# Later transposes in the issue order, with matching gather pacing and deferred loading of the MLP constants

A Trainium2 kernel in raw Bass, reviewed for correctness before it was run.

## The reference

~~~python
import numpy as np
import jax
import jax.numpy as jnp
def _softmax(x, axis=-1):
    return jax.nn.softmax(x, axis=axis)
def _gelu(x):
    return jax.nn.gelu(x, approximate=True)
def _silu(x):
    return jax.nn.silu(x)
def _sigmoid(x):
    return jax.nn.sigmoid(x)
def _layernorm(x, axis=-1, eps=1e-05):
    m = jnp.mean(x, axis=axis, keepdims=True)
    v = jnp.var(x, axis=axis, keepdims=True)
    return (x - m) / jnp.sqrt(v + eps)
def _scatter_add(tgt, idx, src, axis=0):
    return tgt.at[idx].add(src)
def _segment_sum(src, seg, n):
    return jax.ops.segment_sum(src, seg, n)
kernel_name = 'mk_dlrm_tower_d1_rec_r8_325c94'
def setup_inputs(seed: int=0):
    np.random.seed(seed)
    _w = jnp.asarray
    def _rec_inputs():
        import jax
        import jax.numpy as jnp
        _tk = jax.random.key(seed)
        dense_ctx = jax.random.normal(jax.random.fold_in(_tk, 190), (2048, 16), jnp.float32)
        ids = jnp.stack([jax.random.randint(jax.random.fold_in(_tk, 200 + f), (2048,), 0, v, jnp.int32) for f, v in enumerate([12500, 1250, 1250, 125000, 1250, 12500, 125000, 1000, 1000, 125000, 12500, 1250, 12500, 1250, 1000, 1250, 1250, 1250, 1250, 1250, 1000, 1000, 1250, 1000, 1250, 12500, 12500, 1250, 1250, 12500, 1250, 1000, 1000, 1000, 1000, 1250, 1250, 1000, 1000, 1250])], axis=1)
        tbl_0 = 0.05 * jax.random.normal(jax.random.fold_in(_tk, 500 + 0), (12500, 64), jnp.float32)
        tbl_1 = 0.05 * jax.random.normal(jax.random.fold_in(_tk, 500 + 1), (1250, 64), jnp.float32)
        tbl_2 = 0.05 * jax.random.normal(jax.random.fold_in(_tk, 500 + 2), (1250, 64), jnp.float32)
        tbl_3 = 0.05 * jax.random.normal(jax.random.fold_in(_tk, 500 + 3), (125000, 64), jnp.float32)
        tbl_4 = 0.05 * jax.random.normal(jax.random.fold_in(_tk, 500 + 4), (1250, 64), jnp.float32)
        tbl_5 = 0.05 * jax.random.normal(jax.random.fold_in(_tk, 500 + 5), (12500, 64), jnp.float32)
        tbl_6 = 0.05 * jax.random.normal(jax.random.fold_in(_tk, 500 + 6), (125000, 64), jnp.float32)
        tbl_7 = 0.05 * jax.random.normal(jax.random.fold_in(_tk, 500 + 7), (1000, 64), jnp.float32)
        tbl_8 = 0.05 * jax.random.normal(jax.random.fold_in(_tk, 500 + 8), (1000, 64), jnp.float32)
        tbl_9 = 0.05 * jax.random.normal(jax.random.fold_in(_tk, 500 + 9), (125000, 64), jnp.float32)
        tbl_10 = 0.05 * jax.random.normal(jax.random.fold_in(_tk, 500 + 10), (12500, 64), jnp.float32)
        tbl_11 = 0.05 * jax.random.normal(jax.random.fold_in(_tk, 500 + 11), (1250, 64), jnp.float32)
        tbl_12 = 0.05 * jax.random.normal(jax.random.fold_in(_tk, 500 + 12), (12500, 64), jnp.float32)
        tbl_13 = 0.05 * jax.random.normal(jax.random.fold_in(_tk, 500 + 13), (1250, 64), jnp.float32)
        tbl_14 = 0.05 * jax.random.normal(jax.random.fold_in(_tk, 500 + 14), (1000, 64), jnp.float32)
        tbl_15 = 0.05 * jax.random.normal(jax.random.fold_in(_tk, 500 + 15), (1250, 64), jnp.float32)
        tbl_16 = 0.05 * jax.random.normal(jax.random.fold_in(_tk, 500 + 16), (1250, 64), jnp.float32)
        tbl_17 = 0.05 * jax.random.normal(jax.random.fold_in(_tk, 500 + 17), (1250, 64), jnp.float32)
        tbl_18 = 0.05 * jax.random.normal(jax.random.fold_in(_tk, 500 + 18), (1250, 64), jnp.float32)
        tbl_19 = 0.05 * jax.random.normal(jax.random.fold_in(_tk, 500 + 19), (1250, 64), jnp.float32)
        tbl_20 = 0.05 * jax.random.normal(jax.random.fold_in(_tk, 500 + 20), (1000, 64), jnp.float32)
        tbl_21 = 0.05 * jax.random.normal(jax.random.fold_in(_tk, 500 + 21), (1000, 64), jnp.float32)
        tbl_22 = 0.05 * jax.random.normal(jax.random.fold_in(_tk, 500 + 22), (1250, 64), jnp.float32)
        tbl_23 = 0.05 * jax.random.normal(jax.random.fold_in(_tk, 500 + 23), (1000, 64), jnp.float32)
        tbl_24 = 0.05 * jax.random.normal(jax.random.fold_in(_tk, 500 + 24), (1250, 64), jnp.float32)
        tbl_25 = 0.05 * jax.random.normal(jax.random.fold_in(_tk, 500 + 25), (12500, 64), jnp.float32)
        tbl_26 = 0.05 * jax.random.normal(jax.random.fold_in(_tk, 500 + 26), (12500, 64), jnp.float32)
        tbl_27 = 0.05 * jax.random.normal(jax.random.fold_in(_tk, 500 + 27), (1250, 64), jnp.float32)
        tbl_28 = 0.05 * jax.random.normal(jax.random.fold_in(_tk, 500 + 28), (1250, 64), jnp.float32)
        tbl_29 = 0.05 * jax.random.normal(jax.random.fold_in(_tk, 500 + 29), (12500, 64), jnp.float32)
        tbl_30 = 0.05 * jax.random.normal(jax.random.fold_in(_tk, 500 + 30), (1250, 64), jnp.float32)
        tbl_31 = 0.05 * jax.random.normal(jax.random.fold_in(_tk, 500 + 31), (1000, 64), jnp.float32)
        tbl_32 = 0.05 * jax.random.normal(jax.random.fold_in(_tk, 500 + 32), (1000, 64), jnp.float32)
        tbl_33 = 0.05 * jax.random.normal(jax.random.fold_in(_tk, 500 + 33), (1000, 64), jnp.float32)
        tbl_34 = 0.05 * jax.random.normal(jax.random.fold_in(_tk, 500 + 34), (1000, 64), jnp.float32)
        tbl_35 = 0.05 * jax.random.normal(jax.random.fold_in(_tk, 500 + 35), (1250, 64), jnp.float32)
        tbl_36 = 0.05 * jax.random.normal(jax.random.fold_in(_tk, 500 + 36), (1250, 64), jnp.float32)
        tbl_37 = 0.05 * jax.random.normal(jax.random.fold_in(_tk, 500 + 37), (1000, 64), jnp.float32)
        tbl_38 = 0.05 * jax.random.normal(jax.random.fold_in(_tk, 500 + 38), (1000, 64), jnp.float32)
        tbl_39 = 0.05 * jax.random.normal(jax.random.fold_in(_tk, 500 + 39), (1250, 64), jnp.float32)
        _rk = jax.random.fold_in(_tk, 7)
        W_top1 = 0.0354441 * jax.random.normal(jax.random.fold_in(_tk, 801), (796, 512), jnp.float32)
        W_top2 = 0.0441942 * jax.random.normal(jax.random.fold_in(_tk, 802), (512, 256), jnp.float32)
        W_top3 = 0.0625 * jax.random.normal(jax.random.fold_in(_tk, 803), (256, 1), jnp.float32)
        b_top1 = jnp.zeros((512,), jnp.float32)
        b_top2 = jnp.zeros((256,), jnp.float32)
        return (dense_ctx, ids, tbl_0, tbl_1, tbl_2, tbl_3, tbl_4, tbl_5, tbl_6, tbl_7, tbl_8, tbl_9, tbl_10, tbl_11, tbl_12, tbl_13, tbl_14, tbl_15, tbl_16, tbl_17, tbl_18, tbl_19, tbl_20, tbl_21, tbl_22, tbl_23, tbl_24, tbl_25, tbl_26, tbl_27, tbl_28, tbl_29, tbl_30, tbl_31, tbl_32, tbl_33, tbl_34, tbl_35, tbl_36, tbl_37, tbl_38, tbl_39, W_top1, b_top1, W_top2, b_top2, W_top3)
    dense_ctx, ids, tbl_0, tbl_1, tbl_2, tbl_3, tbl_4, tbl_5, tbl_6, tbl_7, tbl_8, tbl_9, tbl_10, tbl_11, tbl_12, tbl_13, tbl_14, tbl_15, tbl_16, tbl_17, tbl_18, tbl_19, tbl_20, tbl_21, tbl_22, tbl_23, tbl_24, tbl_25, tbl_26, tbl_27, tbl_28, tbl_29, tbl_30, tbl_31, tbl_32, tbl_33, tbl_34, tbl_35, tbl_36, tbl_37, tbl_38, tbl_39, W_top1, b_top1, W_top2, b_top2, W_top3 = _rec_inputs()
    def _L0_rec_setup():
        import jax, jax.numpy as jnp
        import numpy as np
        def _pair_indices(num_fields):
            i_idx, j_idx = np.triu_indices(num_fields, k=1)
            return (jnp.asarray(i_idx), jnp.asarray(j_idx))
        key = jax.random.key(seed)
        k1, k2 = jax.random.split(key)
        B, F, D = (256, 40, 64)
        P = F * (F - 1) // 2
        x = jax.random.normal(k1, (B, F, D), dtype=jnp.float32)
        W = jax.random.normal(k2, (P, D, D), dtype=jnp.float32) * (1.0 / np.sqrt(D))
        return {'x': x, 'W': W}
    _L0_rec_all = _L0_rec_setup()
    _L0_rec_in = {k: v for k, v in _L0_rec_all.items() if k in ('W',)}
    del _L0_rec_all
    return {'dense_ctx': dense_ctx, 'ids': ids, 'tbl_0': tbl_0, 'tbl_1': tbl_1, 'tbl_2': tbl_2, 'tbl_3': tbl_3, 'tbl_4': tbl_4, 'tbl_5': tbl_5, 'tbl_6': tbl_6, 'tbl_7': tbl_7, 'tbl_8': tbl_8, 'tbl_9': tbl_9, 'tbl_10': tbl_10, 'tbl_11': tbl_11, 'tbl_12': tbl_12, 'tbl_13': tbl_13, 'tbl_14': tbl_14, 'tbl_15': tbl_15, 'tbl_16': tbl_16, 'tbl_17': tbl_17, 'tbl_18': tbl_18, 'tbl_19': tbl_19, 'tbl_20': tbl_20, 'tbl_21': tbl_21, 'tbl_22': tbl_22, 'tbl_23': tbl_23, 'tbl_24': tbl_24, 'tbl_25': tbl_25, 'tbl_26': tbl_26, 'tbl_27': tbl_27, 'tbl_28': tbl_28, 'tbl_29': tbl_29, 'tbl_30': tbl_30, 'tbl_31': tbl_31, 'tbl_32': tbl_32, 'tbl_33': tbl_33, 'tbl_34': tbl_34, 'tbl_35': tbl_35, 'tbl_36': tbl_36, 'tbl_37': tbl_37, 'tbl_38': tbl_38, 'tbl_39': tbl_39, 'W_top1': W_top1, 'b_top1': b_top1, 'W_top2': W_top2, 'b_top2': b_top2, 'W_top3': W_top3, 'L0_rec_W': _L0_rec_in['W']}
def reference(dense_ctx, ids, tbl_0, tbl_1, tbl_2, tbl_3, tbl_4, tbl_5, tbl_6, tbl_7, tbl_8, tbl_9, tbl_10, tbl_11, tbl_12, tbl_13, tbl_14, tbl_15, tbl_16, tbl_17, tbl_18, tbl_19, tbl_20, tbl_21, tbl_22, tbl_23, tbl_24, tbl_25, tbl_26, tbl_27, tbl_28, tbl_29, tbl_30, tbl_31, tbl_32, tbl_33, tbl_34, tbl_35, tbl_36, tbl_37, tbl_38, tbl_39, W_top1, b_top1, W_top2, b_top2, W_top3, L0_rec_W):
    import jax
    import jax.numpy as jnp
    def _L0_rec_ref(x, W):
        import jax, jax.numpy as jnp
        import numpy as np
        def _pair_indices(num_fields):
            i_idx, j_idx = np.triu_indices(num_fields, k=1)
            return (jnp.asarray(i_idx), jnp.asarray(j_idx))
        B, F, D = x.shape
        i_idx, j_idx = _pair_indices(F)
        vi = x[:, i_idx, :]
        vj = x[:, j_idx, :]
        viW = jnp.einsum('bpd,pde->bpe', vi, W)
        out = jnp.einsum('bpe,bpe->bp', viW, vj)
        return out
    e = jnp.stack([tbl_0[ids[:, 0]], tbl_1[ids[:, 1]], tbl_2[ids[:, 2]], tbl_3[ids[:, 3]], tbl_4[ids[:, 4]], tbl_5[ids[:, 5]], tbl_6[ids[:, 6]], tbl_7[ids[:, 7]], tbl_8[ids[:, 8]], tbl_9[ids[:, 9]], tbl_10[ids[:, 10]], tbl_11[ids[:, 11]], tbl_12[ids[:, 12]], tbl_13[ids[:, 13]], tbl_14[ids[:, 14]], tbl_15[ids[:, 15]], tbl_16[ids[:, 16]], tbl_17[ids[:, 17]], tbl_18[ids[:, 18]], tbl_19[ids[:, 19]], tbl_20[ids[:, 20]], tbl_21[ids[:, 21]], tbl_22[ids[:, 22]], tbl_23[ids[:, 23]], tbl_24[ids[:, 24]], tbl_25[ids[:, 25]], tbl_26[ids[:, 26]], tbl_27[ids[:, 27]], tbl_28[ids[:, 28]], tbl_29[ids[:, 29]], tbl_30[ids[:, 30]], tbl_31[ids[:, 31]], tbl_32[ids[:, 32]], tbl_33[ids[:, 33]], tbl_34[ids[:, 34]], tbl_35[ids[:, 35]], tbl_36[ids[:, 36]], tbl_37[ids[:, 37]], tbl_38[ids[:, 38]], tbl_39[ids[:, 39]]], axis=1)
    z = _L0_rec_ref(e, L0_rec_W)
    z = z.reshape(z.shape[0], -1)
    h = jnp.concatenate([z, dense_ctx], axis=1)
    h = jnp.maximum(h @ W_top1 + b_top1, 0.0)
    h = jnp.maximum(h @ W_top2 + b_top2, 0.0)
    y = h @ W_top3
    return y
_drawn_inputs = setup_inputs
def setup_inputs(seed=0):
    import zlib
    import numpy as np
    out = dict(_drawn_inputs(seed))
    spreads = {'b_top1': (0.0, 0.1), 'b_top2': (0.0, 0.1)}
    factors = {}
    for name, (base, spread) in spreads.items():
        noise = np.random.default_rng([zlib.crc32(name.encode()), seed]).standard_normal(out[name].shape)
        drawn = base * np.exp(spread * noise) if base else spread * noise
        out[name] = jnp.asarray(drawn.astype(out[name].dtype))
    for name, factor in factors.items():
        out[name] = (out[name] * factor).astype(out[name].dtype)
    return out
~~~

## The kernel before

This version passed the check below.

~~~python
import concourse.bass as bass
import concourse.mybir as mybir
import numpy as np
from contextlib import ExitStack
B, F, D, DENSE = 2048, 40, 64, 16
N1, N2 = 512, 256
P128 = 128
GROUPS = 2
GB = B // GROUPS
HALF = 512
CHUNKS = GB // HALF
TILES = GB // P128
PAIRS = F // 2
def block_list():
    out = []
    for k in reversed(range(PAIRS)):
        for i in (2 * k + 1, 2 * k):
            out += [(i, jp) for jp in range(PAIRS - 1, k, -1)]
        out.append((2 * k, k))
    return out
BLOCKS = block_list()
NB = len(BLOCKS)
QUADS = NB // 4
ZQ = 16
ZT = -(-QUADS // ZQ)
DENSE_ROW = 16
W_COLS = 2 * D
LOAD_BLOCKS = 8
FIELDS = F - 1
START = {}
for _n, (_i, _jp) in enumerate(BLOCKS):
    START.setdefault(_i, _n)
COUNT = {i: sum(1 for a, _ in BLOCKS if a == i) for i in START}
def z_place(n, half):
    q, strip = n // 4, n % 4
    return 32 * strip + 2 * (q % ZQ) + half, q // ZQ
U_SLOTS, P_SLOTS, WF_SLOTS, WQ_SLOTS = 3, 8, 2, 3
MLP_STEPS = N1 // P128 + N2 // P128 + 1
def tr_at(r):
    return (r - 1) ** 2 if r >= 2 else -6 + 2 * r
def pe_order():
    steps = []
    for g in range(GROUPS):
        for r in range(PAIRS):
            at = tr_at(r)
            steps.append((g * NB + at - 0.5, ("tr", g, r)))
        for n in range(NB):
            steps.append((g * NB + n, ("main", g, n)))
        for q in range(QUADS):
            at = g * NB + 4 * q + 5.2
            steps.append((min(at, g * NB + NB - 0.6), ("red", g, q)))
        for m in range(MLP_STEPS):
            steps.append((g * NB + NB - 0.55 + 0.001 * m, ("mlp", g, m)))
    return [s for _, s in sorted(steps, key=lambda x: x[0])]
PE_STEPS = pe_order()
U_USES = [s for s in PE_STEPS if s[0] != "red"]
U_AT = {s: k for k, s in enumerate(U_USES)}
def field_seq(g, f):
    return g * FIELDS + (FIELDS - 1 - f)
def hi_key(g, f):
    if f >= FIELDS - 2 and (g or f == FIELDS - 1):
        return g * NB - 0.57 + 0.001 * (FIELDS - 1 - f)
    return g * NB + START[f + 1] + min(0.5 * COUNT[f + 1], 3.0) + 0.1
def act_order():
    steps = []
    for g in range(GROUPS):
        for r in range(PAIRS):
            at = tr_at(r)
            steps.append((g * NB + at - 0.4, ("v", g, r)))
        for f in range(FIELDS):
            steps.append((hi_key(g, f), ("hi", g, f)))
        for q in range(QUADS):
            first = g == 0 and q < WQ_SLOTS
            steps.append((-20 + q if first else g * NB + 4 * q - 8, ("wh", g, q)))
        for t in range(ZT):
            q = min(ZQ * (t + 1), QUADS) - 1
            steps.append((min(g * NB + 4 * q + 5.5, g * NB + NB - 0.58), ("z", g, t)))
        for m in range(MLP_STEPS):
            steps.append((g * NB + NB - 0.55 + 0.001 * m, ("mlp", g, m)))
    return [s for _, s in sorted(steps, key=lambda x: x[0])]
def dve_order():
    steps = []
    for g in range(GROUPS):
        for n in range(NB):
            steps.append((g * NB + n, ("mul", g, n)))
        for f in range(FIELDS):
            steps.append((max(hi_key(g, f) + 0.05, g * NB - 0.01) - 0.00001 * f, ("lo", g, f)))
    return [s for _, s in sorted(steps, key=lambda x: x[0])]
def sp_order():
    steps = []
    for g in range(GROUPS):
        for r in range(PAIRS):
            before = tr_at(r - 1) if r else -8
            steps.append((g * NB + max(before + 0.3, tr_at(r) - 8), ("nat", g, r)))
        for f in range(FIELDS):
            if f >= FIELDS - 2:
                at = g * NB + tr_at(PAIRS - 1 - f // 2) + 0.7 - 0.001 * f
            else:
                at = max(hi_key(g, f + 2) + 0.07, g * NB + 0.001, g * NB + tr_at(PAIRS - 1 - f // 2) - 0.3)
            steps.append((at - 0.00001 * f, ("dup", g, f)))
        for c in range(NB // LOAD_BLOCKS):
            at = g * NB + LOAD_BLOCKS * c - 19
            steps.append((min(at, -18) if g == 0 and c < 2 else at, ("w", g, c)))
    return [s for _, s in sorted(steps, key=lambda x: x[0])]
AHEAD, PACE = 2.5, 3.9
def pool_order():
    total = GROUPS * PAIRS * TILES * 2
    steps, done = [("wl", w) for w in range(WQ_SLOTS)], 0
    for w in range(WQ_SLOTS, GROUPS * QUADS):
        g, q = divmod(w, QUADS)
        pairs = min((4 * q + 3) ** 0.5 + AHEAD, PAIRS)
        need = min(total, max(int((g * PAIRS + pairs) * TILES * 2) + 4, int(PACE * w)))
        steps += [("gather", x) for x in range(done, need)]
        done = max(done, need)
        steps.append(("wl", w))
    return steps
STAGE_TILES = 4
UNIT = STAGE_TILES * 2
def build(nc, ids, tables, dense_t, w_blocks, w1, b1, w2, b2, w3, y):
    fp32, fp32r, i32 = mybir.dt.float32, mybir.dt.float32r, mybir.dt.int32
    ALU = mybir.AluOpType
    ACT = mybir.ActivationFunctionType
    emb = nc.dram_tensor("emb_scratch", [GROUPS, PAIRS, GB, P128], fp32, kind="Internal").ap()
    ctx = ExitStack()
    with ctx:
        def sb(name, shape, dt=fp32):
            return ctx.enter_context(nc.sbuf_tensor(name, shape, dt))
        def sem(name):
            return ctx.enter_context(nc.semaphore(name))
        V = sb("V", [P128, PAIRS, GB])
        dup = sb("dup", [P128, 2, GB])
        hl = sb("hl", [P128, 2, GB], fp32r)
        wf = sb("wf", [P128, WF_SLOTS, LOAD_BLOCKS * W_COLS])
        wh = sb("wh", [P128, WQ_SLOTS, 4 * W_COLS], fp32r)
        wl = sb("wl", [P128, WQ_SLOTS, 4 * W_COLS], fp32r)
        P = sb("P", [P128, P_SLOTS, GB])
        z = sb("z", [P128, ZT, GB])
        w1s = sb("w1s", [P128, ZT, N1])
        w2s = sb("w2s", [P128, N1 // P128, N2])
        w3s = sb("w3s", [P128, N2 // P128])
        b1s = sb("b1s", [P128, N1 // P128])
        b2s = sb("b2s", [P128, N2 // P128])
        stage = sb("stage", [P128, 2, STAGE_TILES, P128])
        nat = sb("nat", [P128, TILES, P128])
        idx = sb("idx", [P128, GROUPS * TILES, F], i32)
        ident = sb("ident", [P128, P128])
        sel = sb("sel", [P128, 62])
        Ups = ctx.enter_context(nc.psum_tensor("Ups", [P128, U_SLOTS, GB], fp32))
        Zps = ctx.enter_context(nc.psum_tensor("Zps", [P128, GB], fp32))
        consts_loaded = sem("consts_loaded")
        idx_loaded = sem("idx_loaded")
        ident_zeroed = sem("ident_zeroed")
        ident_ready = sem("ident_ready")
        sel_zeroed = sem("sel_zeroed")
        sel_ready = sem("sel_ready")
        gathered = [sem("gathered0"), sem("gathered1")]
        emb_written = [sem("emb_written0"), sem("emb_written1")]
        nat_loaded = sem("nat_loaded")
        dup_loaded = [sem("dup_loaded0"), sem("dup_loaded1")]
        wf_loaded = [sem("wf_loaded0"), sem("wf_loaded1")]
        dense_loaded = sem("dense_loaded")
        tr_done = sem("tr_done")
        main_done = sem("main_done")
        red_done = sem("red_done")
        mlp_done = sem("mlp_done")
        mul_done = sem("mul_done")
        lo_done = sem("lo_done")
        v_done = sem("v_done")
        hi_done = sem("hi_done")
        wh_done = sem("wh_done")
        z_done = sem("z_done")
        mlp_out = sem("mlp_out")
        wl_done = sem("wl_done")
        y_written = sem("y_written")
        block = ctx.enter_context(nc.Block())
        def wait(eng, s, value):
            if value > 0:
                eng.wait_ge(s, value)
        @block.sync
        def _(sp):
            sp.dma_start(idx[:, :, :], ids.rearrange("(t p) f -> p t f", p=P128)).then_inc(idx_loaded, 16)
            for dst, src in (
                (w1s[:, :, :], w1), (w2s[:, :, :], w2.rearrange("(k p) n -> p k n", p=P128)),
                (w3s[:, :], w3),
                (b1s[:, :], b1),
                (b2s[:, :], b2),
            ):
                sp.dma_start(dst, src).then_inc(consts_loaded, 16)
            for kind, g, x in sp_order():
                if kind == "w":
                    c = g * (NB // LOAD_BLOCKS) + x
                    wait(sp, wl_done, 2 * (c - 1))
                    wait(sp, wh_done, 2 * (c - 1))
                    for h in range(2):
                        sp.dma_start(wf[D * h:D * h + D, c % WF_SLOTS, :],
                                     w_blocks[:, x * LOAD_BLOCKS * W_COLS:(x + 1) * LOAD_BLOCKS * W_COLS]
                                     ).then_inc(wf_loaded[c % WF_SLOTS], 16)
                elif kind == "nat":
                    m = g * PAIRS + x
                    wait(sp, tr_done, m)
                    wait(sp, emb_written[0], 16 * (m + 1))
                    wait(sp, emb_written[1], 16 * (m + 1))
                    sp.dma_start(nat[:, :, :], emb[g, x].rearrange("(t p) c -> p t c", p=P128)
                                 ).then_inc(nat_loaded, 16)
                else:
                    s = field_seq(g, x)
                    wait(sp, lo_done, s - 1)
                    wait(sp, v_done, g * PAIRS + PAIRS - x // 2)
                    for h in range(2):
                        sp.dma_start(dup[D * h:D * h + D, s % 2, :],
                                     V[D * (x % 2):D * (x % 2) + D, x // 2, :]).then_inc(dup_loaded[s % 2], 16)
            sp.wait_ge(y_written, 16 * GROUPS)
        @block.gpsimd
        def _(pool):
            pool.memset(ident[:, :], 0.0).then_inc(ident_zeroed, 1)
            pool.wait_ge(ident_zeroed, 1)
            pool.affine_select(out=ident[:, :], in_=ident[:, :], compare_op=ALU.not_equal, fill=1.0, base=0,
                               pattern=[[-1, P128]], channel_multiplier=1).then_inc(ident_ready, 1)
            pool.wait_ge(idx_loaded, 16)
            n_units = GROUPS * PAIRS * 2
            def write_out(u):
                g, rest = divmod(u, PAIRS * 2)
                r, h = divmod(rest, 2)
                pool.wait_ge(gathered[u % 2], 16 * UNIT * (u // 2 + 1))
                rows = slice(h * STAGE_TILES * P128, (h + 1) * STAGE_TILES * P128)
                pool.dma_start(emb[g, r, rows, :].rearrange("(t p) c -> p t c", p=P128), stage[:, u % 2, :, :]
                               ).then_inc(emb_written[u % 2], 16)
            for kind, x in pool_order():
                if kind == "gather":
                    u, k = divmod(x, UNIT)
                    g, rest = divmod(u, PAIRS * 2)
                    r, h = divmod(rest, 2)
                    t, f = k // 2, k % 2
                    if k == 0 and u >= 2:
                        pool.wait_ge(emb_written[u % 2], 16 * (u // 2))
                    field = 2 * (PAIRS - 1 - r) + f
                    tile = g * TILES + h * STAGE_TILES + t
                    pool.indirect_dma_start(
                        out=stage[:, u % 2, t, D * f:D * f + D], out_offset=None, in_=tables[field][:, :],
                        in_offset=bass.IndirectOffsetOnAxis(ap=idx[:, tile, field:field + 1], axis=0),
                    ).then_inc(gathered[u % 2], 16)
                    if k == 3 and u >= 1:
                        write_out(u - 1)
                    if u == n_units - 1 and k == UNIT - 1:
                        write_out(u)
                else:
                    c = x // 2
                    pool.wait_ge(wf_loaded[c % WF_SLOTS], 32 * (c // WF_SLOTS + 1))
                    pool.wait_ge(wh_done, x + 1)
                    wait(pool, main_done, 4 * (x - WQ_SLOTS + 1))
                    half = slice((x % 2) * 4 * W_COLS, (x % 2 + 1) * 4 * W_COLS)
                    pool.tensor_tensor(wl[:, x % WQ_SLOTS, :], wf[:, c % WF_SLOTS, half], wh[:, x % WQ_SLOTS, :],
                                       ALU.subtract).then_inc(wl_done, 1)
        @block.scalar
        def _(act):
            act.wait_ge(consts_loaded, 16 * 5)
            for kind, g, x in act_order():
                if kind == "v":
                    slot = U_AT[("tr", g, x)] % U_SLOTS
                    act.wait_ge(tr_done, g * PAIRS + x + 1)
                    if g:
                        act.wait_ge(mul_done, (g - 1) * NB + NB - PAIRS + x + 1)
                    act.copy(V[:, PAIRS - 1 - x, :], Ups[:, slot, :]).then_inc(v_done, 1)
                elif kind == "hi":
                    s = field_seq(g, x)
                    act.wait_ge(dup_loaded[s % 2], 32 * (s // 2 + 1))
                    if s >= 2:
                        g2, f2 = divmod(s - 2, FIELDS)
                        f2 = FIELDS - 1 - f2
                        act.wait_ge(main_done, g2 * NB + START[f2] + COUNT[f2])
                    act.copy(hl[:, s % 2, :], dup[:, s % 2, :]).then_inc(hi_done, 1)
                elif kind == "wh":
                    w = g * QUADS + x
                    c = w // 2
                    act.wait_ge(wf_loaded[c % WF_SLOTS], 32 * (c // WF_SLOTS + 1))
                    wait(act, main_done, 4 * (w - WQ_SLOTS + 1))
                    wait(act, wl_done, w - WQ_SLOTS + 1)
                    half = slice((w % 2) * 4 * W_COLS, (w % 2 + 1) * 4 * W_COLS)
                    act.copy(wh[:, w % WQ_SLOTS, :], wf[:, c % WF_SLOTS, half]).then_inc(wh_done, 1)
                elif kind == "z":
                    act.wait_ge(red_done, g * QUADS + min(ZQ * (x + 1), QUADS))
                    act.copy(z[:, x, :], Zps[:, :]).then_inc(z_done, 1)
                    if x == ZT - 1:
                        act.wait_ge(z_done, (g + 1) * ZT)
                        act.dma_start(z[DENSE_ROW:DENSE_ROW + DENSE, x, :],
                                      dense_t[:, g * GB:(g + 1) * GB]).then_inc(dense_loaded, 16)
                else:
                    slot = U_AT[("mlp", g, x)] % U_SLOTS
                    act.wait_ge(mlp_done, g * MLP_STEPS + x + 1)
                    if x < 4:
                        act.activation(P[:, x, :], Ups[:, slot, :], ACT.Relu, bias=b1s[:, x:x + 1]
                                       ).then_inc(mlp_out, 1)
                    elif x < 6:
                        act.activation(P[:, x, :], Ups[:, slot, :], ACT.Relu, bias=b2s[:, x - 4:x - 3]
                                       ).then_inc(mlp_out, 1)
                    else:
                        act.copy(P[0:1, 6, :], Ups[0:1, slot, :]).then_inc(mlp_out, 1)
                        act.wait_ge(mlp_out, (g + 1) * MLP_STEPS)
                        act.dma_start(y[g * GB:(g + 1) * GB, :].rearrange("n o -> o n"), P[0:1, 6, :]
                                      ).then_inc(y_written, 16)
        @block.vector
        def _(dve):
            dve.memset(sel[:, :], 0.0).then_inc(sel_zeroed, 1)
            dve.wait_ge(sel_zeroed, 1)
            dve.memset(sel[0:D, 30:31], 1.0).then_inc(sel_ready, 1)
            dve.memset(sel[D:P128, 31:32], 1.0).then_inc(sel_ready, 1)
            for kind, g, x in dve_order():
                if kind == "mul":
                    n = g * NB + x
                    slot = U_AT[("main", g, x)] % U_SLOTS
                    dve.wait_ge(main_done, n + 1)
                    dve.wait_ge(v_done, g * PAIRS + PAIRS - BLOCKS[x][1])
                    wait(dve, red_done, (n - P_SLOTS) // 4 + 1)
                    if g and x < P_SLOTS:
                        dve.wait_ge(y_written, 16 * g)
                        dve.wait_ge(mlp_done, MLP_STEPS * g)
                    dve.tensor_tensor(P[:, n % P_SLOTS, :], Ups[:, slot, :], V[:, BLOCKS[x][1], :], ALU.mult
                                      ).then_inc(mul_done, 1)
                else:
                    s = field_seq(g, x)
                    dve.wait_ge(hi_done, s + 1)
                    dve.tensor_tensor(hl[D:P128, s % 2, :], dup[D:P128, s % 2, :], hl[D:P128, s % 2, :], ALU.subtract
                                      ).then_inc(lo_done, 1)
        @block.tensor
        def _(pe):
            pe.wait_ge(ident_ready, 1)
            pe.wait_ge(sel_ready, 2)
            pe.wait_ge(consts_loaded, 16 * 5)
            def wait_slot(step):
                k = U_AT[step] - U_SLOTS
                if k < 0:
                    return
                kind, g, x = U_USES[k]
                if kind == "main":
                    pe.wait_ge(mul_done, g * NB + x + 1)
                elif kind == "tr":
                    pe.wait_ge(v_done, g * PAIRS + x + 1)
                else:
                    pe.wait_ge(mlp_out, g * MLP_STEPS + x + 1)
            for step in PE_STEPS:
                kind, g, x = step
                if kind != "red":
                    wait_slot(step)
                    slot = U_AT[step] % U_SLOTS
                if kind == "tr":
                    m = g * PAIRS + x
                    pe.wait_ge(nat_loaded, 16 * (m + 1))
                    for t in range(TILES):
                        last = pe.transpose(Ups[:, slot, P128 * t:P128 * (t + 1)], nat[:, t, :], ident[:, :])
                    last.then_inc(tr_done, 1)
                elif kind == "main":
                    i = BLOCKS[x][0]
                    w, s = g * QUADS + x // 4, field_seq(g, i)
                    pe.wait_ge(wh_done, w + 1)
                    pe.wait_ge(wl_done, w + 1)
                    pe.wait_ge(lo_done, s + 1)
                    cols = slice((x % 4) * W_COLS, (x % 4 + 1) * W_COLS)
                    for c in range(CHUNKS):
                        out = Ups[:, slot, HALF * c:HALF * (c + 1)]
                        v = hl[:, s % 2, HALF * c:HALF * (c + 1)]
                        pe.matmul(out, wh[:, w % WQ_SLOTS, cols], v, start=True, stop=False)
                        last = pe.matmul(out, wl[:, w % WQ_SLOTS, cols], v, start=False, stop=True)
                    last.then_inc(main_done, 1)
                elif kind == "red":
                    q = x % ZQ
                    pe.wait_ge(mul_done, g * NB + 4 * x + 4)
                    if q == 0:
                        wait(pe, z_done, g * ZT + x // ZQ)
                    for c in range(CHUNKS):
                        for strip in range(4):
                            n = g * NB + 4 * x + strip
                            last = pe.matmul(Zps[32 * strip:32 * strip + 32, HALF * c:HALF * (c + 1)],
                                             sel[:, 30 - 2 * q:62 - 2 * q],
                                             P[:, n % P_SLOTS, HALF * c:HALF * (c + 1)],
                                             start=q == 0, stop=q == ZQ - 1 or x == QUADS - 1)
                    last.then_inc(red_done, 1)
                elif x < 4:
                    for c in range(CHUNKS):
                        for k in range(ZT):
                            if x == 0 and c == 0 and k >= ZT - 2:
                                pe.wait_ge(z_done, g * ZT + k + 1)
                            if x == 0 and c == 0 and k == ZT - 1:
                                pe.wait_ge(dense_loaded, 16 * (g + 1))
                            last = pe.matmul(Ups[:, slot, HALF * c:HALF * (c + 1)],
                                             w1s[:, k, P128 * x:P128 * (x + 1)], z[:, k, HALF * c:HALF * (c + 1)],
                                             start=k == 0, stop=k == ZT - 1)
                    last.then_inc(mlp_done, 1)
                elif x < 6:
                    m = x - 4
                    for c in range(CHUNKS):
                        for k in range(4):
                            if x == 4 and c == 0:
                                pe.wait_ge(mlp_out, g * MLP_STEPS + k + 1)
                            last = pe.matmul(Ups[:, slot, HALF * c:HALF * (c + 1)],
                                             w2s[:, k, P128 * m:P128 * (m + 1)], P[:, k, HALF * c:HALF * (c + 1)],
                                             start=k == 0, stop=k == 3)
                    last.then_inc(mlp_done, 1)
                else:
                    for c in range(CHUNKS):
                        for k in range(2):
                            if c == 0:
                                pe.wait_ge(mlp_out, g * MLP_STEPS + 5 + k)
                            last = pe.matmul(Ups[0:1, slot, HALF * c:HALF * (c + 1)], w3s[:, k:k + 1],
                                             P[:, 4 + k, HALF * c:HALF * (c + 1)], start=k == 0, stop=k == 1)
                    last.then_inc(mlp_done, 1)
def kernel(**inputs):
    import concourse.bacc as bacc
    from concourse.bass_utils import run_bass_kernel_spmd
    W = np.asarray(inputs["L0_rec_W"])
    first = {}
    for i in range(F):
        first[i] = sum(F - 1 - a for a in range(i))
    wb = np.zeros((D, NB, 2, D), W.dtype)
    for n, (i, jp) in enumerate(BLOCKS):
        for half in range(2):
            j = 2 * jp + half
            if j > i:
                wb[:, n, half, :] = W[first[i] + j - i - 1]
    W1 = np.asarray(inputs["W_top1"])
    w1 = np.zeros((P128, ZT, N1), W1.dtype)
    for n, (i, jp) in enumerate(BLOCKS):
        for half in range(2):
            j = 2 * jp + half
            if j > i:
                row, tile = z_place(n, half)
                w1[row, tile] = W1[first[i] + j - i - 1]
    pairs = F * (F - 1) // 2
    w1[DENSE_ROW:DENSE_ROW + DENSE, ZT - 1] = W1[pairs:]
    arrays = {
        "ids": np.ascontiguousarray(inputs["ids"]),
        "dense_t": np.ascontiguousarray(np.asarray(inputs["dense_ctx"]).T),
        "w_blocks": wb.reshape(D, NB * W_COLS),
        "w1": w1,
        "b1": np.ascontiguousarray(np.asarray(inputs["b_top1"]).reshape(-1, P128).T),
        "w2": np.ascontiguousarray(inputs["W_top2"]),
        "b2": np.ascontiguousarray(np.asarray(inputs["b_top2"]).reshape(-1, P128).T),
        "w3": np.ascontiguousarray(np.asarray(inputs["W_top3"]).reshape(-1, P128).T),
    }
    for f in range(F):
        arrays[f"tbl_{f}"] = np.ascontiguousarray(inputs[f"tbl_{f}"])
    nc = bacc.Bacc("TRN2", target_bir_lowering=False, num_devices=1)
    t = {k: nc.dram_tensor(k, a.shape, mybir.dt.from_np(a.dtype), kind="ExternalInput").ap()
         for k, a in arrays.items()}
    y = nc.dram_tensor("y", [B, 1], mybir.dt.float32, kind="ExternalOutput").ap()
    build(nc, t["ids"], [t[f"tbl_{f}"] for f in range(F)], t["dense_t"], t["w_blocks"], t["w1"], t["b1"],
          t["w2"], t["b2"], t["w3"], y)
    r = run_bass_kernel_spmd(nc, [arrays], core_ids=[0])
    return r.results[0]["y"]
~~~

## The change

The change shortens the start of the kernel and brings embedding data in closer to its use. From round 5 on, `tr_at` places each pair's transpose seven block steps before the first block that needs it, so the gathers get more time, and the Pool order is retuned (`AHEAD`, the square-root offset, one unit of gathers issued first). The MLP weights and biases are no longer loaded at the head of the SP queue. They are issued just before weight chunk 5, and ScalarE and TensorE wait for them only at the first MLP step.

~~~diff
--- before.py
+++ after.py
@@ -36,9 +36,9 @@
     return 32 * strip + 2 * (q % ZQ) + half, q // ZQ
 U_SLOTS, P_SLOTS, WF_SLOTS, WQ_SLOTS = 3, 8, 2, 3
 MLP_STEPS = N1 // P128 + N2 // P128 + 1
 def tr_at(r):
-    return (r - 1) ** 2 if r >= 2 else -6 + 2 * r
+    return max((r - 1) ** 2, r * r - 7) if r >= 2 else -6 + 2 * r
 def pe_order():
     steps = []
     for g in range(GROUPS):
         for r in range(PAIRS):
@@ -101,15 +101,16 @@
         for c in range(NB // LOAD_BLOCKS):
             at = g * NB + LOAD_BLOCKS * c - 19
             steps.append((min(at, -18) if g == 0 and c < 2 else at, ("w", g, c)))
     return [s for _, s in sorted(steps, key=lambda x: x[0])]
-AHEAD, PACE = 2.5, 3.9
+AHEAD, PACE = 1.1, 3.9
 def pool_order():
     total = GROUPS * PAIRS * TILES * 2
-    steps, done = [("wl", w) for w in range(WQ_SLOTS)], 0
+    done = UNIT
+    steps = [("gather", x) for x in range(UNIT)] + [("wl", w) for w in range(WQ_SLOTS)]
     for w in range(WQ_SLOTS, GROUPS * QUADS):
         g, q = divmod(w, QUADS)
-        pairs = min((4 * q + 3) ** 0.5 + AHEAD, PAIRS)
+        pairs = min((4 * q + 9) ** 0.5 + AHEAD, PAIRS)
         need = min(total, max(int((g * PAIRS + pairs) * TILES * 2) + 4, int(PACE * w)))
         steps += [("gather", x) for x in range(done, need)]
         done = max(done, need)
         steps.append(("wl", w))
@@ -178,16 +179,17 @@
                 eng.wait_ge(s, value)
         @block.sync
         def _(sp):
             sp.dma_start(idx[:, :, :], ids.rearrange("(t p) f -> p t f", p=P128)).then_inc(idx_loaded, 16)
-            for dst, src in (
-                (w1s[:, :, :], w1), (w2s[:, :, :], w2.rearrange("(k p) n -> p k n", p=P128)),
-                (w3s[:, :], w3),
-                (b1s[:, :], b1),
-                (b2s[:, :], b2),
-            ):
-                sp.dma_start(dst, src).then_inc(consts_loaded, 16)
             for kind, g, x in sp_order():
+                if (kind, g, x) == ("w", 0, 5):
+                    for dst, src in (
+                        (w1s[:, :, :], w1), (w2s[:, :, :], w2.rearrange("(k p) n -> p k n", p=P128)),
+                        (w3s[:, :], w3),
+                        (b1s[:, :], b1),
+                        (b2s[:, :], b2),
+                    ):
+                        sp.dma_start(dst, src).then_inc(consts_loaded, 16)
                 if kind == "w":
                     c = g * (NB // LOAD_BLOCKS) + x
                     wait(sp, wl_done, 2 * (c - 1))
                     wait(sp, wh_done, 2 * (c - 1))
@@ -252,9 +254,8 @@
                     pool.tensor_tensor(wl[:, x % WQ_SLOTS, :], wf[:, c % WF_SLOTS, half], wh[:, x % WQ_SLOTS, :],
                                        ALU.subtract).then_inc(wl_done, 1)
         @block.scalar
         def _(act):
-            act.wait_ge(consts_loaded, 16 * 5)
             for kind, g, x in act_order():
                 if kind == "v":
                     slot = U_AT[("tr", g, x)] % U_SLOTS
                     act.wait_ge(tr_done, g * PAIRS + x + 1)
@@ -285,8 +286,10 @@
                         act.dma_start(z[DENSE_ROW:DENSE_ROW + DENSE, x, :],
                                       dense_t[:, g * GB:(g + 1) * GB]).then_inc(dense_loaded, 16)
                 else:
                     slot = U_AT[("mlp", g, x)] % U_SLOTS
+                    if g == 0 and x == 0:
+                        act.wait_ge(consts_loaded, 16 * 5)
                     act.wait_ge(mlp_done, g * MLP_STEPS + x + 1)
                     if x < 4:
                         act.activation(P[:, x, :], Ups[:, slot, :], ACT.Relu, bias=b1s[:, x:x + 1]
                                        ).then_inc(mlp_out, 1)
@@ -324,9 +327,8 @@
         @block.tensor
         def _(pe):
             pe.wait_ge(ident_ready, 1)
             pe.wait_ge(sel_ready, 2)
-            pe.wait_ge(consts_loaded, 16 * 5)
             def wait_slot(step):
                 k = U_AT[step] - U_SLOTS
                 if k < 0:
                     return
@@ -374,8 +376,10 @@
                                              P[:, n % P_SLOTS, HALF * c:HALF * (c + 1)],
                                              start=q == 0, stop=q == ZQ - 1 or x == QUADS - 1)
                     last.then_inc(red_done, 1)
                 elif x < 4:
+                    if g == 0 and x == 0:
+                        pe.wait_ge(consts_loaded, 16 * 5)
                     for c in range(CHUNKS):
                         for k in range(ZT):
                             if x == 0 and c == 0 and k >= ZT - 2:
                                 pe.wait_ge(z_done, g * ZT + k + 1)
~~~

## The check

The check is the build for the chip, then a run in the instruction-level simulator with its race detector on. The run must end, and the outputs must be finite and agree with the reference within bounds. The ways it can end:

A. it passes
B. a data race: two accesses to the same memory (SBUF, PSUM or DRAM) that nothing orders, a PSUM bank conflict among them
C. a semaphore race: a wait that different increments can meet, or an increment or clear that is not ordered with a wait and can change what the wait sees
D. deadlock or hang: instructions wait on each other for ever, whether the build finds the cycle, the simulator stops, or the run times out
E. NaN or inf turns up in an output or on the way
F. wrong values: finite, but they differ from the reference by more than the check allows
G. a read of memory that was never written or still holds another tile's data, or an access out of bounds
H. the build refuses the kernel: no space, an operand or instruction that the hardware rules do not allow, or a check of the builder such as low-precision accumulation
I. the chip stops the program with an error

## The review, before the run

**Constants.** The five DMAs now precede `("w", 0, 5)`, a key that occurs once (21), so `consts_loaded` still ends at 80. Only MLP steps read `w1s`, `w2s`, `w3s`, `b1s` and `b2s`. PE and ACT each wait for 80 at g 0, x 0, which precedes every such read on that engine. Safe.

**Gathers.** The first unit (8 gathers) goes to stage slot 0 and needs no `emb_written`. `write_out(0)` still follows at unit 1, k 3. Later reuse keeps `pool.wait_ge(emb_written[u % 2], 16 * (u // 2))`. Safe.

**Gather pacing.** `wl` w waits for `main_done` 4(w−2), so PE must have passed rounds with r² − 7.5 < 4w − 9. Round r needs 16(r+1)+4 gathers issued. The code issues int(16(√(4w+9)+1.1))+4, which is enough. At the group boundary `PACE` gives 386 at w 99, against 356 needed for two rounds of group 1. Safe.

**Buffers.**
- `nat` is guarded by `tr_done`, and `dup` by `lo_done`.
- `hl` is guarded by `main_done`, the `Ups` slots by `wait_slot`, and `P` by `red_done`.
- `Zps` is guarded by `z_done` and `red_done`.
- None of these waits changed. The slot maps derive from the same `PE_STEPS`, so they move together. No new race is visible.

**Issue order on ACT.** This place deserves the least trust. `tr_at` moved, but `hi_key` did not. ACT runs its list in order, and the list holds both the evacuation `v` (key `tr_at(r) - 0.4`) and the rounding copy `hi`.

Pair k is transposed in round r = 19 − k. For field f = 2k+1, `START[f+1]` = r² − r, so for r ≥ 6 `hi_key` = r² − r + 3.1. The evacuation of the same pair formerly had key r² − 2r + 0.6, always earlier. It is now r² − 7.4 for r ≥ 5. The `hi` step therefore precedes its own `v` once r ≥ 11.

With numbers:
- r = 10, field 19: `hi` at 93.1, `v` at 92.6. The order is still right.
- r = 11, field 17: `START[18]` = 110 and `COUNT[18]` = 11, so `hi` is at 113.1. `tr_at(11)` = max(100, 114) = 114, so `v` is at 113.6. The order is reversed.

What follows at field 17 of group 0:
- s = 21, so ACT executes `act.wait_ge(dup_loaded[s % 2], 32 * (s // 2 + 1))`, which asks for 352 on `dup_loaded[1]`. That needs all eleven odd loads, field 17's included.
- SP issues that load only after `wait(sp, v_done, g * PAIRS + PAIRS - x // 2)`, which is `v_done` ≥ 12.
- The twelfth increment comes from `("v", 0, 11)`, which writes `V[:, 8, :]` and stands after the blocked `hi` on ACT.
- Nothing else increments `v_done`. ACT waits for SP and SP waits for ACT.

The other engines then stop too. DVE blocks at `lo` for field 17 (key 113.15), waiting for `hi_done` 22, before mul 114. PE can run transpose 11 and mains 114 and 115. Main 116 reuses the transpose's `Ups` slot and waits for `v_done` 12. Pool stalls on `wh_done` or `main_done`. This is not a matter of timing; the cycle is in the program order.

**Could another fault come first?** Up to block 113 every wait can be met, and no access loses its ordering. The output is never written, so wrong values cannot be reported ahead of the stop. Shapes, dtypes, space and operand forms are untouched.

A remedy would clamp `tr_at` so that `v` precedes `hi_key` of field 2k+1, or move `hi_key` after `tr_at`.

Chances: A 2%, B 1%, C 1%, D 94%, E 0.5%, F 0.5%, G 0.5%, H 0.5%, I 0%.

Forecast: D.

## The result

The version deadlocked.

~~~text
DeadlockException: Deadlock detected!
simulate(): machine quiescent with 6 timeline(s) still parked — deadlock:
  core 0 I-1747: parked on SemWait { wait: SyncWait { sync_type: semaphore, id: 124, ant_name: Some("wh_done"), wait_mode: sem_ge_imm, wait_value: Some(32), wait_reg: None }, receive_overhead_ns: 8 }
  core 0 I-253: parked on SemWait { wait: SyncWait { sync_type: semaphore, id: 122, ant_name: Some("v_done"), wait_mode: sem_ge_imm, wait_value: Some(12), wait_reg: None }, receive_overhead_ns: 0 }
  core 0 I-4093: parked on SemWait { wait: SyncWait { sync_type: semaphore, id: 112, ant_name: Some("dup_loaded1"), wait_mode: sem_ge_imm, wait_value: Some(352), wait_reg: None }, receive_overhead_ns: 4 }
  core 0 I-5577: parked on SemWait { wait: SyncWait { sync_type: semaphore, id: 123, ant_name: Some("hi_done"), wait_mode: sem_ge_imm, wait_value: Some(22), wait_reg: None }, receive_overhead_ns: 7 }
  core 0 I-5580: parked on DeviceAcquire { device: Engine { engine: DVE, component: WAIT_STAGE }, role: OTHER, parts: DeviceParts { mask: 65535, mode: 0 } }
  core 0 I-9754: parked on SemWait { wait: SyncWait { sync_type: semaphore, id: 122, ant_name: Some("v_done"), wait_mode: sem_ge_imm, wait_value: Some(12), wait_reg: None }, receive_overhead_ns: 12 }
  Core 0: ACT waits for SP, SP waits for ACT.
  Core 0: ACT is stuck at I-4093 (EventSemaphore, just before kernel.py:272): dup_loaded1 (Sem112) is 320 and must be >= 352. SP I-253 (DMACopy, kernel.py:212) would add 16, but SP is stuck at it; 57 more instructions would add to it.
  Core 0: SP is stuck at I-253 (DMACopy, kernel.py:212): v_done (Sem122) is 11 and must be >= 12. ACT I-4096 (TensorCopy, kernel.py:264) would add 1, but comes 2 instructions after I-4093, where ACT is stuck; 28 more instructions would add to it.
  Core 0: PL is stuck at I-1747 (EventSemaphore, just before kernel.py:254): wh_done (Sem124) is 31 and must be >= 32. ACT I-4100 (TensorCopy, kernel.py:280) would add 1, but comes 4 instructions after I-4093, where ACT is stuck; 168 more instructions would add to it.
  Core 0: PE is stuck at I-9754 (EventSemaphore, just before kernel.py:363): v_done (Sem122) is 11 and must be >= 12. ACT I-4096 (TensorCopy, kernel.py:264) would add 1, but comes 2 instructions after I-4093, where ACT is stuck; 28 more instructions would add to it.
  Core 0: DVE is stuck at I-5577 (TensorTensor, kernel.py:325): hi_done (Sem123) is 21 and must be >= 22. ACT I-4094 (TensorCopy, kernel.py:272) would add 1, but comes 1 instruction after I-4093, where ACT is stuck; 56 more instructions would add to it.
~~~

## The repair

A later version passed the same check. Against the failing version:

~~~diff
--- before.py
+++ after.py
@@ -37,7 +37,7 @@
 U_SLOTS, P_SLOTS, WF_SLOTS, WQ_SLOTS = 3, 8, 2, 3
 MLP_STEPS = N1 // P128 + N2 // P128 + 1
 def tr_at(r):
-    return max((r - 1) ** 2, r * r - 7) if r >= 2 else -6 + 2 * r
+    return max((r - 1) ** 2, r * r - r - 4) if r >= 2 else -6 + 2 * r
 def pe_order():
     steps = []
     for g in range(GROUPS):
@@ -102,7 +102,7 @@
             at = g * NB + LOAD_BLOCKS * c - 19
             steps.append((min(at, -18) if g == 0 and c < 2 else at, ("w", g, c)))
     return [s for _, s in sorted(steps, key=lambda x: x[0])]
-AHEAD, PACE = 1.1, 3.9
+AHEAD, PACE = 2.0, 3.9
 def pool_order():
     total = GROUPS * PAIRS * TILES * 2
     done = UNIT
~~~

## Which parts matter

Each of these was run through the same check:

- only the part of the repair at lines 40 to 40 (from `return max((r - 1) ** 2, r * r - 7) if r >= 2 else -6 + 2 * r`) of the failing version: deadlocked, as before
- only the part of the repair at lines 105 to 105 (from `AHEAD, PACE = 1.1, 3.9`) of the failing version: deadlocked, as before

## Why

**The fault.** The changed line is `return max((r - 1) ** 2, r * r - 7) if r >= 2 else -6 + 2 * r`. It moves the key of the `v` step, `tr_at(r) - 0.4`, but `hi_key` stays where it was. ACT issues both kinds of step from one sorted list.

Pair k is handled in round r = 19 − k. For its odd field f = 2k+1, `START[f + 1]` is r² − r, so `hi` sits at r² − r + 3.1 once the `min` gives 3. The pair's `v` now sits at r² − 7.4, which is later as soon as r ≥ 11. At r = 11, field 17, `hi` is at 113.1 and `v` at 113.6.

**The cycle, in code order.**
- ACT: the wait of `hi` for field 17 comes first, then `v` of round 11. The field has s = 21, so it waits for `dup_loaded[1]` ≥ 32·11 = 352. Ten odd loads have given 320.
- SP: the `dup` load of field 17 would supply the rest. Its wait `wait(sp, v_done, g * PAIRS + PAIRS - x // 2)` asks for 20 − 8 = 12, and `v_done` is 11.
- The twelfth `v_done` comes from the `v` that stands behind ACT's blocked wait.

So ACT waits for SP and SP for ACT, as the tool says. The others are downstream:
- DVE needs `hi_done` 22 for field 17.
- PE needs `v_done` 12 to reuse the slot of transpose 11.
- Pool, at `wl` 31, needs `wh_done` 32, and that `wh` (key 116) stands behind the same ACT wait.

**The repair, line 40.** With `r * r - r - 4`, `v` sits at r² − r − 4.4 for r ≥ 5, which is 7 steps before the odd field's `hi` at r = 5 and 7.5 steps from r = 6 on. For r from 2 to 4 the old `(r - 1) ** 2` applies. This removes the printed cycle at its root.

**The repair, line 105.** Line 40 alone still deadlocked. Its ACT, SP, PE and DVE orders are those of the passing version; only the Pool order differs. The remaining cycle must therefore run through Pool. No message of that run is printed, but the counts give one:
- Now `tr_at(17)` = 268, so `v` of round 17 (267.6) precedes `wh` 69 (268) on ACT.
- That `v` needs transpose 17, and so `nat` 17. SP's `nat` 17 needs `emb_written[1]` ≥ 16·18, which includes the write of unit 35.
- `write_out(35)` is issued at unit 36, k = 3, which is gather 291 counted from 0. So 292 gathers must be issued.
- With `AHEAD` 1.1, before `wl` 69 Pool has issued int(16·(√285 + 1.1)) + 4 = 291. `PACE` gives only 269.
- Pool's `wl` 69 stands before that last gather and waits for `wh_done` 70, which stands behind ACT's `v` 17.

Pool is one gather short. `AHEAD` 2.0 gives 306 at that point.

By the same count 1.1 is enough for this wait under the failing version's `tr_at`, because the transposes come later there; no run reached that point. The value becomes too small when line 40 moves them earlier, so the two lines must change together. Line 105 alone deadlocked because it leaves ACT's reversed order untouched.

Both lines change program order, so they cure the fault rather than quiet the check. The deferred constants, the first unit of gathers and the `4 * q + 9` term remain in the passing version and have no part in it.

**Not settled.** The stopping point of the line-40 run is counted here, not printed. Whether a smaller `AHEAD`, or a later `hi_key` with the old `tr_at`, would do is not run.

## On a chip

Yes, it would hang. By the code, ACT and SP each hold, behind an unsatisfied wait, the only instructions that could satisfy the other, so timing cannot help. The Trainium skill, "Debugging Trainium Hangs", lists an unsatisfiable set of semaphore waits among the causes of a kernel hang.

## The review in hindsight

The forecast was right and named the same cycle, with the same counter values, as the tool. The deciding step was to compare the key that moved (`tr_at`) with the one that did not (`hi_key`) on the same in-order engine, and to put numbers in at r = 10 and r = 11.

Its gather check has a real gap, though it does not affect this version. "`wl` w waits for `main_done` 4(w−2), so PE must have passed rounds with r² − 7.5 < 4w − 9" leaves out the other wait, `pool.wait_ge(wh_done, x + 1)`. Through ACT's order that wait demands `v` of every round with a key below 4w − 8, which is the tighter condition. With the repaired `tr_at` and `AHEAD` 1.1, the review's test first asks for round 17 at `wl` 70, where 293 gathers suffice. The `wh_done` test asks for it at `wl` 69, where 291 of 292 are issued.

For the same reason the suggested remedy may be incomplete, depending on how far `tr_at` is moved; neither form of it was run as stated. It clamps `tr_at` or moves `hi_key` and says nothing of Pool pacing, while the run of line 40 alone shows that moving `tr_at` earlier can need more gathers ahead.

## What to carry to other kernels

When a schedule is built from sort keys, moving one key means rechecking every pair on the same engine in which one step needs the other through a second engine, here `hi` through `dup` back to `v`. Compare the formulas over the whole range of the index: this order held up to r = 10 and reversed at r = 11. Check producer pacing again after any such move, against every wait of the producer and not only the most obvious one; here one gather too few is enough, by count, to close another cycle.
